# A change to a kernel

A Trainium2 kernel in raw Bass. Each change is traced through the code before it is run; then its result is given, and at the end why.

## The inputs

From the reference program:

~~~python
kernel_name = 'mk_decoder_preln_d1_seqx_r8_77fd4f'
~~~

The reference program's inputs, by name, type and shape:

~~~text
x: float32 [8, 128, 128]
ctx_1024: float32 [8, 128, 128]
mask_Bx1xSxS2_bk1: bool [8, 1, 128, 128]
L0_attn_Wq_w: float32 [128, 128]
L0_attn_Wq_b: float32 [128]
L0_attn_Wk_w: float32 [128, 128]
L0_attn_Wk_b: float32 [128]
L0_attn_Wv_w: float32 [128, 128]
L0_attn_Wv_b: float32 [128]
L0_attn_convq_w: float32 [128, 128, 3]
L0_attn_convq_b: float32 [128]
L0_attn_convk_w: float32 [128, 128, 3]
L0_attn_convk_b: float32 [128]
L0_attn_qproj_w: float32 [128, 256]
L0_attn_qproj_b: float32 [128]
L0_attn_kproj_w: float32 [128, 256]
L0_attn_kproj_b: float32 [128]
L0_attn_tau1_w: float32 [256, 1, 3]
L0_attn_tau1_b: float32 [256]
L0_attn_tau2_w: float32 [16, 256, 1]
L0_attn_tau2_b: float32 [16]
L0_attn_del1_w: float32 [256, 1, 3]
L0_attn_del1_b: float32 [256]
L0_attn_del2_w: float32 [16, 256, 1]
L0_attn_del2_b: float32 [16]
L0_attn_out_w: float32 [128, 128]
L0_attn_out_b: float32 [128]
L0_xattn_Wq: float32 [128, 128]
L0_xattn_bq: float32 [128]
L0_xattn_Wk: float32 [128, 128]
L0_xattn_bk: float32 [128]
L0_xattn_Wv: float32 [128, 128]
L0_xattn_bv: float32 [128]
L0_xattn_Wo: float32 [128, 128]
L0_xattn_bo: float32 [128]
L0_ffn_router_w: float32 [64, 128]
L0_ffn_e_bias: float32 [64]
L0_ffn_Wg: float32 [64, 128, 64]
L0_ffn_Wu: float32 [64, 128, 64]
L0_ffn_Wd: float32 [64, 64, 128]
L0_ffn_SWg: float32 [128, 128]
L0_ffn_SWu: float32 [128, 128]
L0_ffn_SWd: float32 [128, 128]
~~~

## The kernel

This version passes the check below. Parts that the changes do not touch are left out, as marked.

~~~python
from contextlib import ExitStack
import concourse.bass as bass
from concourse import mybir
F32 = mybir.dt.float32
F32R = mybir.dt.float32r
F16 = mybir.dt.float16
BF16 = mybir.dt.bfloat16
I32 = mybir.dt.int32
U8 = mybir.dt.uint8
ALU = mybir.AluOpType
ACT = mybir.ActivationFunctionType
AX = mybir.AxisListType
P = 128
B = 8
T = B * P
H, DK = 16, 8
G = 4
J = H // G
HALF = T // 2
E, I = 64, 64
PAIRS = E * I // P
GE = 8
TOP_GROUPS, TOP_K = 4, 8
# ... lines 24 to 30 stand in the diff
RING = 8
ROWS = 4
FIRST = RING - ROWS
BODY = 8
LOOPS = ((8, 2), (40, 3))
SCALE = DK ** -0.5
# ... lines 37 to 39 left out
PACK_A = dict(ident=P, woT=P, ones_rows=1, wqT=P, wkT=P, wvT=P, cq=3 * P, ck=3 * P, qp1T=P, qp2T=P, kp1T=P, kp2T=P,
              tau1=6, tau1b=2, del1=6, del1b=2, tau2T=32, del2T=32,
              bq=1, bk=1, cqb=1, ckb=1, qpb=1, kpb=1, tau2b=1, bv=P, bo=P, del2b=H)
PACK_B = dict(wq=P, wk=P, wv=P, wo=P, bq=1, bk=1, bv=P, bo=P, routerT=E, e_bias=E)
def columns(pack):
    at, out = 0, {}
    for name, n in pack.items():
        out[name] = (at, at + n)
        at += n
    return out, at
def decoder_layer(nc, x, ctxT, mask, pack_a, pack_b, w3, rowsd, outT):
    cols_a, n_a = columns(PACK_A)
    cols_b, n_b = columns(PACK_B)
    with ExitStack() as ctx:
        def sb(name, shape, dt=F32):
            return ctx.enter_context(nc.sbuf_tensor(name, shape, dt))
# ... lines 56 to 61 stand in the diff
        pb = sb("pb", [P, n_b])
        A = lambda name: pa[:, cols_a[name][0]:cols_a[name][1]]
        Bw = lambda name: pb[:, cols_b[name][0]:cols_b[name][1]]
        ident = A("ident")
        ring = sb("ring", [P, RING, 3, P])
# ... lines 67 to 85 left out
        probs = conv[:, :, :, :].rearrange("p a b t -> p (a b t)").rearrange("p (i j t) -> p i j t", i=8, j=J)
        tau2r = sb("tau2r", [P, 2, H, DK])
        edelta = sb("edelta", [P, B, H])
# ... lines 89 to 91 left out
        qhl = sb("qhl", [P, 2, B, P], F32R)
        khl = [sb(f"khl{n}", [P, 2, B, P], F32R) for n in range(2)]
        pick = sb("pick", [P, 4, G, P], F32R)
        qst = sb("qst", [P, G, B, P], F32R)
        kst = [sb(f"kst{n}", [P, G, B, P], F32R) for n in range(2)]
        kbd = sb("kbd", [P, 2, G, J, P], F32R)
        qbd = sb("qbd", [P, 2, G, J, P], F32R)
        vs = [sb(f"vs{n}", [P, B, H, DK + 1]) for n in range(2)]
        rawmax = sb("rawmax", [P, 2, G, J])
        negmax = sb("negmax", [P, P], F32R)
        key_rows = sb("key_rows", [P, G])
        on = sb("on", [P, H, DK])
        rec = sb("rec", [P, H])
        onT = sb("onT", [P, P])
        xhl = khl[1][:, :, :, :].rearrange("p a b t -> p a (b t)")
# ... lines 107 to 119 left out
        parts = kst[0][:, :, :, :].rearrange("p g b t -> p (g b) t")
        whigu, wlogu = (parts[:, 8 * i:8 * i + 8, :].rearrange("p (k m) c -> p k m c", k=4) for i in range(2))
        whid, wlod = (parts[:, 16 + 4 * i:20 + 4 * i, :] for i in range(2))
# ... lines 123 to 145 left out
        v_copied = sem("v_copied")
# ... lines 147 to 158 left out
        khi_ready = sem("khi_ready")
        klo_ready = sem("klo_ready")
        qhi_ready = sem("qhi_ready")
        qlo_ready = sem("qlo_ready")
        q_stacked = sem("q_stacked")
        k_stacked = sem("k_stacked")
# ... lines 165 to 170 stand in the diff
        kbd_first = sem("kbd_first")
        mask_ready = sem("mask_ready")
        const_ready = sem("const_ready")
        (scored, maxed, max_split, max_turned, qbd_high, qbd_ready, scoredT, exped, pv_done, o_copied, o_turned, normed,
         on_turned, on_copied, projected, residual) = (sem(n) for n in (
# ... lines 176 to 191 left out
        rows_ready = sem("rows_ready")
# ... lines 193 to 217 left out
        def normalise(eng, link, n, lo, hi, fused):
            v, y, a, vh = (nwt[:, i, lo:hi] for i in range(4))
            eng.wait_ge(stats_ready, B * n + hi)
            link(eng.tensor_scalar(v, mv[:, lo:hi, 1], EPS, None, ALU.add))
# ... lines 222 to 231 left out
            if n > 0:
                eng.wait_ge(xT_done, 2 * n - 1 + lo // 4)
            for b in range(lo, hi):
                eng.tensor_scalar(xn[:, b, :], xres[:, b, :], mv[:, b, 0:1], nwt[:, 1, b:b + 1],
                                  ALU.subtract, ALU.mult).then_inc(xn_ready, 1)
        def add_bias(eng, bias, lo, hi, done):
            eng.wait_ge(xn_ready, done)
            eng.tensor_tensor(xres[:, lo:hi, :], xres[:, lo:hi, :],
                              bias.unsqueeze(1).broadcast_to([P, hi - lo, P]), ALU.add).then_inc(bias_added, 1)
# ... lines 241 to 250 stand in the diff
            before = k // ROWS - 1 - (1 if k > PER_HALF and k % ROWS == PER_HALF % ROWS else 0)
            return 32 * (BODY // ROWS) * it + (32 * before + 32)
        def over_units(eng, body, last, first=0):
            n = first
# ... lines 255 to 262 left out
            for k in range(n, last):
                body(0, k)
        @block.sync
        def _(sp):
            sp.dma_start(xres[:, :, :], x.rearrange("(b p) d -> p b d", p=P)).then_inc(ld_x, 16)
            sp.dma_start(pa[:, 0:n_a], pack_a).then_inc(ld_a, 16)
            sp.dma_start(ctxs[:, :, :], ctxT.rearrange("p (b t) -> p b t", b=B)).then_inc(ld_ctx, 16)
            sp.dma_start(pb[:, :], pack_b).then_inc(ld_b, 16)
            sp.dma_start(masku[:, :, :], mask.rearrange("b q k -> q b k")).then_inc(ld_mask, 16)
# ... lines 272 to 285 stand in the diff
                    sp.wait_ge(wlogu_ready, n + (1 - RING))
                    sp.wait_ge(wlod_ready, n + (1 - RING))
                    src = w3v[:, pair, :, :] if isinstance(it, int) else w3v[:, bass.ds(pair, 1), :, :]\
                        .rearrange("p o m c -> p (o m) c")
                    sp.dma_start(ring[:, k % RING, :, :], src).then_inc(ld_w[k % RING], 16)
# ... lines 291 to 294 left out
                if kc != PER_HALF:
                    sp.wait_ge(gate_scaled, BODY * it + (kc + 1 - ROWS))
                    e0 = 2 * BODY * it + (2 * (kc - PER_HALF * c) - 2)
                    for r in range(2):
                        src = rowsd[c, bass.ds(e0 + r, 1), :] if not isinstance(it, int) else rowsd[c, e0 + r:e0 + r + 1, :]
                        sp.dma_start(spread[I * r:I * r + I, kc % ROWS, :, :].rearrange("p b t -> p (b t)"),
                                     src.broadcast_to([I, HALF])).then_inc(ld_c[kc % ROWS], 16)
            def rows_out(c):
                sp.wait_ge(rowsT_copied, c + 1)
                sp.dma_start(rowsd[c, :, :], coef_rows[:, c, :]).then_inc(rows_stored, 16)
                sp.wait_ge(rows_stored, 16 * (c + 1))
            rows_out(0)
            over_units(sp, load, UNITS + ROWS, RING)
            for c in range(2):
                sp.wait_ge(out_copied, c + 1)
                sp.dma_start(outT[:, HALF * c:HALF * c + HALF], outs[:, c, :]).then_inc(stored, 16)
            sp.wait_ge(stored, 32)
        @block.tensor
        def _(pe):
            def half(t, c, shift=1):
                return t[:, 4 * c:4 * c + 4, shift:shift + P]
            def mm(out, lhsT, rhs, start=True, stop=True):
                return pe.matmul(out, lhsT, rhs, start=start, stop=stop)
            def turn_inputs(n, c, out):
                for b in range(4 * c, 4 * c + 4):
                    pe.wait_ge(xn_ready, B * n + b + 1)
                    last = pe.transpose(out[:, P * (b % 4):P * (b % 4) + P], xn[:, b, :], ident)
                last.then_inc(xT_done, 1)
            def stack(out, m, hl, c, g, signal):
                mm(out[:, :], pick[:, m, g, :], hl[:, 0, 4 * c:4 * c + 4, :], True, False)
                mm(out[:, :], pick[:, m + 1, g, :], hl[:, 1, 4 * c:4 * c + 4, :], False, True).then_inc(signal, 1)
            pe.wait_ge(ld_a, 16)
            for n, (conv_w, proj, bias) in enumerate((("cq", "qp2T", "cqb"), ("ck", "kp2T", "ckb"))):
# ... lines 328 to 336 left out
            for c in range(2):
                pe.wait_ge(xT_copied, c + 1)
                mm(bank[5 + c][:, :], A("wqT"), half(xnT, c)).then_inc(in_done, 1)
            for c in range(2):
                mm(bank[7 - 7 * c][:, :], A("wkT"), half(xnT, c)).then_inc(in_done, 1)
            pe.wait_ge(fold_copied, 4)
            pe.wait_ge(in_copied, 2)
            for c in range(2):
                for k in range(3):
                    last = mm(bank[5 + c][:, :], foldq[:, k, :], half(qin, c, k), k == 0, k == 2)
                last.then_inc(q_done, 1)
            pe.wait_ge(gelu_done, 2)
            pe.wait_ge(const_ready, 1)
            for c in range(2):
                for r in range(2):
                    last = mm(bank[3 + c][:, :], tau2r[:, r, :, :], conv[:, r, 4 * c:4 * c + 4, :], r == 0, r == 1)
                last.then_inc(tau_done, 1)
            pe.wait_ge(in_copied, 4)
            for c in range(2):
                for k in range(3):
                    last = mm(bank[7 - 7 * c][:, :], foldk[:, k, :], half(kin, c, k), k == 0, k == 2)
                last.then_inc(k_done, 1)
            for c in range(2):
                mm(bank[1 + c][:, :], Bw("wk"), ctxs[:, 4 * c:4 * c + 4, :]).then_inc(k2_done, 1)
            def values(n, c, out):
                for b in range(4 * c, 4 * c + 4):
                    last = mm(out[:, P * (b % 4):P * (b % 4) + P], xnT[:, b, 1:1 + P] if n == 0 else ctxs[:, b, :],
                              A("wvT") if n == 0 else Bw("wv"))
                last.then_inc(v_done, 1)
            pe.wait_ge(picks_ready, 1)
            pe.wait_ge(q_ready, 2)
            pe.wait_ge(khi_ready, 2)
            pe.wait_ge(qlo_ready, 1)
            pe.wait_ge(klo_ready, 2)
            for g in range(G):
                wait(pe, qst_ready, g - 1)
                stack(bank[5 + g % 2], 0, qhl, 0, g, q_stacked)
                wait(pe, kst_ready, g - 1)
                stack(bank[7 - 7 * (g % 2)], 2, khl[0], 0, g, k_stacked)
            pe.wait_ge(tau_ready, 2)
            pe.wait_ge(gelu_done, 4)
            d0 = cols_a["del2T"][0]
            for b in range(B):
                for r in range(2):
# ... lines 381 to 406 stand in the diff
                if g == 0 and s == 0:
                    pe.wait_ge(kbd_first_high, 1)
# ... lines 409 to 418 stand in the diff
                    pe.matmul(out[:, :].rearrange("p (g k) -> p g k", g=J), identb[:, :],
                              maskb[:, b, :].unsqueeze(1).broadcast_to([P, J, P]), start=True, stop=False)
                mm(out[:, :], qst[:, g, b, :], kbd[:, s % 2, g, :, :], n == 0, True).then_inc(scored, 1)
            def turn_max(s):
                wait(pe, qbd_high, s)
                wait(pe, qbd_ready, s)
                wait(pe, qst_odd, {8: 2, 12: 4}.get(s, 0))
                pe.matmul(bank[5][:, :], identr[:, :], qst[:, :, s % B, :], start=True, stop=False,
                          skip_group_check=True)
                pe.wait_ge(max_split, s + 1)
                pe.matmul(bank[5][:, :].rearrange("p (g t) -> p g t", g=G), negmax[:, :],
                          identr[:, :].unsqueeze(1).broadcast_to([P, G, P]), start=False, stop=True,
                          skip_group_check=True).then_inc(max_turned, 1)
            def scoresT(s, g):
# ... lines 433 to 437 left out
                wait(pe, exped, i - 1)
                out = bank[2 + i % 2]
                if n == 1:
                    pe.matmul(out[:, :].rearrange("p (g q) -> p g q", g=J), maskb[:, b, :],
                              identb[:, :].unsqueeze(1).broadcast_to([P, J, P]), start=True, stop=False)
                mm(out[:, :], kst[n][:, g, b, :], qbd[:, s % 2, g, :, :], n == 0, True).then_inc(scoredT, 1)
            def pv(s, g):
                i = G * s + g
                pe.wait_ge(exped, i + 1)
                if g == 0:
                    wait(pe, o_copied, s)
                for j in range(J):
                    last = mm(bank[4][32 * j:32 * j + DK + 1, P * g:P * g + P], vs[s // B][:, s % B, J * g + j, :],
                              probs[:, i % 8, j, :])
                last.then_inc(pv_done, 1)
            def turn_out(s):
                pe.wait_ge(o_copied, s + 1)
                wait(pe, residual, s)
                for g in range(G):
                    last = pe.transpose(bank[6][:, P * g:P * g + P], oT[:, g, :], ident)
                last.then_inc(o_turned, 1)
            def turn_on(s):
                pe.wait_ge(normed, s + 1)
                pe.transpose(bank[6][:, 0:P], on[:, :, :].rearrange("p h d -> p (h d)"), ident)\
                    .then_inc(on_turned, 1)
            def project(s):
# ... lines 464 to 471 stand in the diff
                mm(bank[7][:, :], Bw("wq"), half(xnT, c)).then_inc(q_done, 1)
# ... lines 473 to 479 stand in the diff
            r0, r1 = cols_b["routerT"]
            def router_scores(c, out):
                pe.wait_ge(x3T_ready, c + 1)
                for b in range(4 * c, 4 * c + 4):
                    last = mm(out[:, E * (b % 4):E * (b % 4) + E], xnT[:, b, 1:1 + P], pb[:, r0:r1])
                last.then_inc(logits_done, 1)
            pe.wait_ge(kst_ready, G)
            pe.wait_ge(klo_ready, 3)
            pe.wait_ge(khi_ready, 3)
            scores(0, 0)
            scores(0, 1)
            pe.wait_ge(qst_ready, G)
            for c in range(2):
                values(0, c, bank[6 - 2 * c])
            scores(0, 2)
            scores(0, 3)
            for s in range(STEPS + 1):
                now, ahead = s < STEPS, s + 1 < STEPS
                inputs, making = {6: 0, 10: 1}.get(s), {7: 0, 11: 1}.get(s)
                early = ahead and making is None
                if early:
                    scores(s + 1, 0)
                if now:
# ... lines 503 to 509 stand in the diff
                    pe.wait_ge(xhi_ready, 1)
                    router_scores(0, bank[7])
                if s >= 2 and now:
                    project(s - 2)
                if s == 0:
                    pe.wait_ge(klo_ready, 4)
                    pe.wait_ge(khi_ready, 4)
                    pe.wait_ge(delta_sum, 1)
                if s == 1:
                    pe.wait_ge(v_copied, 1)
# ... lines 520 to 523 left out
                if s >= 1:
                    pv(s - 1, 0)
                    pv(s - 1, 1)
                    if early:
                        scores(s + 1, 2)
                    pv(s - 1, 2)
                    pv(s - 1, 3)
                    if not now:
# ... lines 532 to 538 stand in the diff
                if early:
# ... lines 540 to 546 stand in the diff
                if now:
                    scoresT(s, 2)
                if making is not None:
                    scores(s + 1, 0)
                    second_stack(making, 2)
                    scores(s + 1, 1)
                if now:
                    scoresT(s, 3)
                if making is not None:
                    second_stack(making, 3)
                if making is not None:
                    turn_out(s - 1)
# ... lines 559 to 565 stand in the diff
                    turn_inputs(2, 0, bank[7])
                if 1 <= s < STEPS:
                    turn_on(s - 1)
            def accumulate_residual(b):
                pe.wait_ge(residual, B + b + 1)
                pe.matmul(bank[b // 4][:, P * (b % 4):P * (b % 4) + P], xres[:, b, :], ident,
                          start=(b % 4 == 0), stop=False, skip_group_check=True)
            def products(it, k, of=(0, 1)):
# ... lines 574 to 576 left out
                for m in of:
                    freed = gate_scaled if isinstance(it, int) and n - 2 < FIRST else h_done
                    out, signal, used = ((bank[2 + p], gate_done, gate_scaled), (bank[4 + p], up_done, freed))[m]
                    wait(pe, used, n + (-1))
# ... lines 581 to 583 left out
            def turn_coefficients(c):
                pe.wait_ge(coef_ready, c + 1)
                for b in range(4):
                    last = pe.transpose(bank[6 - 5 * c][0:E, P * b:P * b + P], coef[:, b, :], ident)
                last.then_inc(rowsT_done, 1)
# ... lines 589 to 599 left out
            def unit(it, k):
# ... lines 601 to 623 left out
                if peeled and 1 <= n < FIRST:
                    wait(pe, h_done, n - 1)
# ... lines 626 to 652 left out
        def _(act):
            def half(t, c, shift=0):
                return t[:, 4 * c:4 * c + 4, shift:shift + P]
            def four(b):
                return bank[b][:, :].rearrange("p (b t) -> p b t", b=4)
            def copy_inputs(n, c, b):
                act.wait_ge(xT_done, 2 * n + c + 1)
                act.activation(half(xnT, c, 1), four(b), ACT.Copy).then_inc(xT_copied, 1)
# ... lines 661 to 673 left out
            def biased(dst, n, bias, banks):
                for c in range(2):
                    act.wait_ge(in_done, 2 * n + c + 1)
                    act.activation(half(dst, c, 1), four(banks[c]), ACT.Identity, bias=A(bias)).then_inc(in_copied, 1)
            def high_keys(n, c, b, bias):
                act.activation(half(khl[n][:, 0, :, :], c), four(b), ACT.Identity, bias=bias).then_inc(khi_ready, 1)
            def stacked_keys(n, c, g, b=7):
                act.wait_ge(k_stacked, G * (2 * n + c) + g + 1)
                act.activation(half(kst[n][:, g, :, :], c), four(b), ACT.Identity,
                               bias=key_rows[:, g:g + 1]).then_inc(kst_ready, 1)
# ... lines 684 to 691 left out
            for c in range(2):
                act.wait_ge(tau_done, c + 1)
                act.activation(half(tauT, c), four(3 + c), ACT.Sigmoid, bias=A("tau2b")).then_inc(tau_ready, 1)
            def high_queries(c):
                act.wait_ge(q_ready, c + 1)
                act.activation(half(qhl[:, 0, :, :], c), half(qc, c), ACT.Copy).then_inc(qhi_ready, 1)
# ... lines 698 to 707 left out
            for g in range(G):
                stacked_keys(0, 0, g, 7 - 7 * (g % 2))
            act.wait_ge(rows_ready, 3)
            act.wait_ge(kst_ready, G)
            for j in range(2):
                r = slice(32 * j, 32 * j + 32)
                last = act.activation(kbd[r, 0, :, j, :], kst[0][r, :, 0, :].bitcast(F32), ACT.Copy)
            last.then_inc(kbd_first_high, 1)
# ... lines 716 to 720 left out
            def copy_o(s):
                act.wait_ge(pv_done, G * s + G)
                wait(act, o_turned, s)
                act.activation(oT[:, :, :].rearrange("p g t -> p (g t)"), bank[4][:, :], ACT.Copy)\
                    .then_inc(o_copied, 1)
            def copy_on(s):
                act.wait_ge(on_turned, s + 1)
                wait(act, projected, s)
                act.activation(onT[:, :], bank[6][:, 0:P], ACT.Copy).then_inc(on_copied, 1)
            def exponential(s, g):
                i = G * s + g
                act.wait_ge(scoredT, i + 1)
                wait(act, pv_done, i - 7)
                act.activation(probs[:, i % 8, :, :].rearrange("p j t -> p (j t)"), bank[2 + i % 2][:, :],
                               ACT.Exp, scale=SCALE).then_inc(exped, 1)
# ... lines 736 to 742 stand in the diff
                last.then_inc(qbd_high, 1)
            def expert_inputs(c, b):
                act.wait_ge(xT_done, 4 + c + 1)
                act.activation(half(xnT, c, 1), four(b), ACT.Copy).then_inc(x3T_ready, 1)
                act.activation(xhl[:, 0, HALF * c:HALF * c + HALF].rearrange("p (b t) -> p b t", b=4),
                               four(b), ACT.Copy).then_inc(xhi_ready, 1)
# ... lines 749 to 751 left out
                               ACT.Sigmoid).then_inc(scores_ready, 1)
            def high_gate_up(it, k):
                act.wait_ge(ld_w[k % RING], loaded(it, k))
                act.activation(whigu[:, k % 4, :, :], ring[:, k % RING, 0:2, :], ACT.Copy).then_inc(whigu_ready, 1)
            def high_down(it, k):
                act.wait_ge(ld_w[k % RING], loaded(it, k))
                act.activation(whid[:, k % 4, :], ring[:, k % RING, 2, :], ACT.Copy).then_inc(whid_ready, 1)
# ... lines 759 to 778 stand in the diff
                        .then_inc(qhi_ready, 1)
                if s == STEPS - 1:
                    act.wait_ge(logits_done, 1)
                    act.activation(sc[:, 0:HB, :], bank[7][:, 0:HE].rearrange("p (b e) -> p b e", b=HB), ACT.Exp,
# ... lines 783 to 793 stand in the diff
                    exponential(s, 2)
                if making is not None:
# ... lines 796 to 802 stand in the diff
                    expert_inputs(0, 7)
                if s >= 1:
                    copy_on(s - 1)
            def unit(it, k):
# ... lines 807 to 809 left out
                out = sg[:, 4 * p:4 * p + 4, :] if peeled and n < FIRST else four(2 + p)
                act.activation(out, four(2 + p), ACT.Silu).then_inc(silu_done, 1)
                if not peeled or FIRST - 2 <= n < UNITS - 2:
                    wait(act, up_done, n + (-1))
                    high_gate_up(it, k + 2)
                if not peeled or n >= FIRST:
                    wait(act, down_done, n + (-3))
# ... lines 817 to 830 left out
            def copy_rows(c, b):
                act.wait_ge(rowsT_done, c + 1)
                act.activation(coef_rows[:, c, :], bank[b][0:E, :], ACT.Copy).then_inc(rowsT_copied, 1)
            def high_product(it, k):
                act.wait_ge(h_done, BODY * it + (k + 1))
                wait(act, down_done, BODY * it + (k - 3))
                act.activation(hhi[:, k % 4, :].rearrange("p (b t) -> p b t", b=4), hx[k % 4],
                               ACT.Copy).then_inc(hhi_ready, 1)
            over_units(act, unit, UNITS)
            for c in range(2):
                act.wait_ge(down_done, PER_HALF * (c + 1))
                act.activation(outs[:, c, :], bank[c][:, :], ACT.Copy).then_inc(out_copied, 1)
        @block.vector
        def _(dve):
# ... lines 845 to 848 left out
            def half(t, c, shift=0):
                return t[:, 4 * c:4 * c + 4, shift:shift + P]
            def four(b):
                return bank[b][:, :].rearrange("p (b t) -> p b t", b=4)
# ... lines 853 to 862 left out
            dve.tensor_copy(tau2r[:, :, :, :].rearrange("p r h d -> p (r h) d"),
                            pa[:, t0:t0 + 2 * H].unsqueeze(2).broadcast_to([P, 2 * H, DK])).then_inc(const_ready, 1)
            for n, (dst, proj) in enumerate(((foldq, "qp1T"), (foldk, "kp1T"))):
# ... lines 866 to 868 left out
            for n, bias in enumerate(("qpb", "kpb")):
# ... lines 870 to 879 left out
            dve.wait_ge(xT_copied, 2)
            later_taps(0, "tau1")
            later_taps(1, "del1")
            dve.tensor_reduce(key_rows[:, :].unsqueeze(2).unsqueeze(3),
# ... lines 884 to 893 stand in the diff
            steps[0] += 2
            def values(n, c, bias, b0):
                dve.wait_ge(v_done, 2 * n + c + 1)
                for b in range(4 * c, 4 * c + 4):
                    last = dve.tensor_tensor(
                        vs[n][:, b, :, 0:DK],
                        bank[b0][:, P * (b % 4):P * (b % 4) + P].rearrange("p (h d) -> p h d", h=H),
                        bias.rearrange("p (h d) -> p h d", h=H), ALU.add)
                last.then_inc(v_copied, 1)
            for c in range(2):
                dve.wait_ge(q_done, c + 1)
                dve.wait_ge(tau_ready, c + 1)
                dve.scalar_tensor_tensor(out=half(qc, c), in0=four(5 + c), scalar=foldb[:, 0:1], in1=half(tauT, c),
                                         op0=ALU.add, op1=ALU.mult).then_inc(q_ready, 1)
            def low_queries(n, c):
                dve.wait_ge(qhi_ready, 2 * n + c + 1)
                dve.tensor_tensor(half(qhl[:, 1, :, :], c), half(qc, c), half(qhl[:, 0, :, :], c).bitcast(F32),
                                  ALU.subtract).then_inc(qlo_ready, 1)
            def low_keys(n, c, b, bias):
                dve.wait_ge(khi_ready, 2 * n + c + 1)
                dve.scalar_tensor_tensor(out=half(khl[n][:, 1, :, :], c), in0=four(b), scalar=bias,
                                         in1=half(khl[n][:, 0, :, :], c).bitcast(F32), op0=ALU.add,
                                         op1=ALU.subtract).then_inc(klo_ready, 1)
# ... lines 917 to 922 left out
            for g in range(G):
                dve.wait_ge(q_stacked, g + 1)
                dve.tensor_copy(half(qst[:, g, :, :], 0), four(5 + g % 2)).then_inc(qst_ready, 1)
            low_keys(1, 1, 2, Bw("bk"))
            dve.wait_ge(kst_ready, G)
            for j in range(2, J):
                r = slice(32 * j, 32 * j + 32)
                last = dve.tensor_copy(kbd[r, 0, :, j, :], kst[0][r, :, 0, :].bitcast(F32))
            last.then_inc(kbd_first, 1)
            low_queries(0, 1)
            def maximum(s, g):
                i = G * s + g
                dve.wait_ge(scored, i + 1)
                dve.tensor_reduce(rawmax[:, s % 2, g, :].unsqueeze(2), bank[i % 2][:, :].rearrange("p (j k) -> p j k", j=J),
                                  AX.X, ALU.max, negate=True).then_inc(maxed, 1)
            def split_max(s):
                dve.wait_ge(maxed, G * s + G)
                wait(dve, max_turned, s)
                cols = negmax[:, :].rearrange("p (j m c) -> p m j c", j=J, c=2)[:, 0:G, :, :]
                link(dve.tensor_copy(cols[:, :, :, 0:1], rawmax[:, s % 2, :, :].unsqueeze(3)))
                dve.tensor_tensor(cols[:, :, :, 1:2], rawmax[:, s % 2, :, :].unsqueeze(3),
                                  cols[:, :, :, 0:1].bitcast(F32), ALU.subtract).then_inc(max_split, 1)
# ... lines 945 to 951 stand in the diff
            def norm(s):
                dve.wait_ge(o_turned, s + 1)
                o = bank[6][:, :].rearrange("p (h c) -> p h c", h=H)
                link(dve.reciprocal(rec[:, :].unsqueeze(2), o[:, :, DK:DK + 1]))
                wait(dve, on_turned, s)
                dve.tensor_tensor(on[:, :, :], o[:, :, 0:DK], rec[:, :].unsqueeze(2).broadcast_to([P, H, DK]),
# ... lines 958 to 986 left out
            def score_with_bias(c):
                dve.wait_ge(scores_ready, c + 1)
                link(dve.tensor_tensor(sfc[:, :, :, :].rearrange("p b g e -> p b (g e)"), sc[:, half_of(c), :],
                                       Bw("e_bias").unsqueeze(1).broadcast_to([P, HB, E]), ALU.add))
# ... lines 991 to 994 left out
            def later_round(i):
                hi, lo = (a4, b4) if i == 0 else (rounds[0][1][0], rounds[0][1][3])
                width, (nh, t1, t2, nl) = rounds[i]
                note(dve.tensor_tensor(t1, hi[:, :, 0:width], hi[:, :, width:2 * width], ALU.min))
                note(dve.tensor_tensor(t2, lo[:, :, 0:width], lo[:, :, width:2 * width], ALU.max))
                link(dve.tensor_tensor(nh, hi[:, :, 0:width], hi[:, :, width:2 * width], ALU.max))
                link(dve.tensor_tensor(nl, t1, t2, ALU.max))
            def last_round():
                later_round(1)
                hi, lo = rounds[1][1][0], rounds[1][1][3]
                link(dve.tensor_tensor(gs, hi[:, :, 0].rearrange("p (b g) -> p b g", g=GE),
                                       lo[:, :, 0].rearrange("p (b g) -> p b g", g=GE), ALU.add))
# ... lines 1007 to 1010 left out
            def compare_groups(c):
                other = gs.unsqueeze(2).broadcast_to([P, HB, GE, GE])
                own = gs.unsqueeze(3).broadcast_to([P, HB, GE, GE])
                note(dve.tensor_tensor(gcmp[:, 0, :, :, :], other, own, ALU.is_gt))
                link(dve.tensor_tensor(gcmp[:, 1, :, :, :], other, own, ALU.is_equal))
            def rank_groups(c):
                dve.wait_ge(ones_ready, 3 + GE)
                lowb = low[:, :, :].rearrange("p g f -> p (g f)").unsqueeze(1).broadcast_to([P, HB, GE * GE])
                link(dve.tensor_tensor(f2(2), f2(1), lowb, ALU.mult))
                link(dve.tensor_tensor(f2(0), f2(0), f2(2), ALU.add))
            def mask_groups(c):
                link(dve.tensor_reduce(rank, gcmp[:, 0, :, :, :].rearrange("p b g f -> p (b g) f"), AX.X, ALU.add))
                link(dve.scalar_tensor_tensor(out=masked[:, :, :].rearrange("p b (g e) -> p (b g) e", g=GE),
                                              in0=rank.unsqueeze(2).broadcast_to([P, NG, E // GE]),
# ... lines 1025 to 1034 left out
            def keep_scores(c):
                wait(dve, rowsT_done, c)
# ... lines 1037 to 1039 left out
                link(dve.tensor_reduce(wsum, coef[:, :, :], AX.X, ALU.add))
                link(dve.tensor_scalar(wsum, wsum, 1e-20, None, ALU.add))
                link(dve.reciprocal(wsum, wsum))
            def coefficients(c):
                dve.scalar_tensor_tensor(out=coef[:, :, :], in0=coef[:, :, :], scalar=ROUTE_SCALE,
                                         in1=wsum.unsqueeze(2).broadcast_to([P, HB, E]), op0=ALU.mult,
                                         op1=ALU.mult).then_inc(coef_ready, 1)
            def second_stacked(c, g):
                dve.wait_ge(q_stacked, G * (2 + c) + g + 1)
                dve.tensor_copy(half(qst[:, g, :, :], c), four(5)).then_inc(qst_odd, 1)
            dve.wait_ge(rows_ready, 3)
            dve.wait_ge(ones_ready, 3)
            dve.wait_ge(delta_done, 1)
            dve.tensor_tensor(edelta[:, :, :], bank[3][:, 0:B * H].rearrange("p (b h) -> p b h", b=B),
                              A("del2b").unsqueeze(1).broadcast_to([P, B, H]), ALU.add).then_inc(delta_sum, 1)
            maximum(0, 0)
            maximum(0, 1)
            values(0, 0, A("bv"), 6)
            maximum(0, 2)
            maximum(0, 3)
            values(0, 1, A("bv"), 4)
            dve.wait_ge(v_copied, 2)
            dve.memset(bank[4][:, :], 0.0).then_inc(bank4_zeroed, 1)
            for s in range(STEPS + 1):
# ... lines 1064 to 1073 left out
                if s in (2, 3):
                    values(1, s - 2, Bw("bv"), 7)
                if ahead and not early:
                    c = 0 if s == 7 else 1
                    dve.wait_ge(qhi_ready, 3 + c)
                    dve.scalar_tensor_tensor(out=half(qhl[:, 1, :, :], c), in0=four(7), scalar=Bw("bq"),
                                             in1=half(qhl[:, 0, :, :], c).bitcast(F32), op0=ALU.add,
                                             op1=ALU.subtract).then_inc(qlo_ready, 1)
# ... lines 1082 to 1086 left out
                elif ahead:
# ... lines 1088 to 1108 left out
            def early_product(n):
# ... lines 1110 to 1112 left out
                dve.tensor_tensor(hx[n], sg[:, 4 * p:4 * p + 4, :], four(4 + p), ALU.mult).then_inc(gate_scaled, 1)
# ... lines 1114 to 1116 left out
            def early_coefficients(n):
                dve.wait_ge(gate_scaled, n + 1)
                dve.wait_ge(coefb_done, n)
                dve.tensor_tensor(hx[n], hx[n], four(6 + n % 2), ALU.mult).then_inc(h_done, 1)
# ... lines 1121 to 1132 left out
            def scale_gate(it, k):
                n, p = BODY * it + k, k % 2
                peeled = isinstance(it, int)
                gate, out = four(2 + p), scaled[:, 4 * p:4 * p + 4, :]
# ... lines 1137 to 1142 left out
            def unit(it, k):
# ... lines 1144 to 1148 left out
                wait(dve, hlo_ready, n + (-3))
                dve.tensor_tensor(hx[k % 4], scaled[:, 4 * p:4 * p + 4, :], four(4 + p), ALU.mult).then_inc(h_done, 1)
# ... lines 1151 to 1169 left out
        def _(pool):
            for t in (xnT, qin, kin):
                pool.memset(t[:, :, 0:1], 0.0).then_inc(pads_ready, 1)
                pool.memset(t[:, :, P + 1:P + 2], 0.0).then_inc(pads_ready, 1)
            pool.memset(kbd[:, :, :, :, :].bitcast(F32), 0.0).then_inc(rows_ready, 1)
            pool.memset(pick[:, :, :, :].bitcast(F32), 0.0).then_inc(rows_ready, 1)
            for v in vs:
# ... lines 1177 to 1182 stand in the diff
                pool.memset(low[:, g, 0:g], 1.0).then_inc(ones_ready, 1)
            pool.wait_ge(ld_a, 16)
            add_bias(pool, A("bo"), 0, B, B)
            pool.wait_ge(ld_mask, 16)
            pool.tensor_scalar(maskb[:, :, :], masku[:, :, :], MASKED, None, ALU.mult).then_inc(mask_ready, 1)
            link, steps = chain(pool, pool_step)
            pool.wait_ge(delta_ready, 2)
            pool.wait_ge(v_copied, 2)
# ... lines 1191 to 1196 stand in the diff
            pool.tensor_copy(sel[:, :, :], ident[0:E, 0:SPREAD].unsqueeze(2).broadcast_to([E, SPREAD, I])).then_inc(sel_ready, 1)
            pool.wait_ge(sel_ready, 1)
            pool.wait_ge(ld_b, 16)
            for c in range(2):
                normalise(pool, link, 1, 4 * c, 4 * c + 4, False)
# ... lines 1202 to 1236 left out
def kernel(**inputs):
# ... lines 1238 to 1245 left out
    row = lambda v: np.broadcast_to(v.reshape(1, -1), (P, v.size))
    taps = lambda w: w.transpose(0, 2, 1).reshape(P, 3 * P)
    second = lambda w: w.reshape(H, P, 2).transpose(1, 2, 0).reshape(P, 2 * H)
    part_a = dict(
        ident=np.eye(P, dtype=np.float32),
        ones_rows=col(np.float32(np.arange(P) % 32 < 2)), wqT=att("Wq_w").T, wkT=att("Wk_w").T, wvT=att("Wv_w").T,
        cq=taps(att("convq_w")), ck=taps(att("convk_w")),
        qp1T=att("qproj_w")[:, :P].T, qp2T=att("qproj_w")[:, P:].T,
        kp1T=att("kproj_w")[:, :P].T, kp2T=att("kproj_w")[:, P:].T,
# ... lines 1255 to 1259 left out
        tau2b=col(np.broadcast_to(att("tau2_b").reshape(H, 1), (H, DK))),
        woT=att("out_w").T, bv=row(att("Wv_b")), bo=row(att("out_b")), del2b=row(att("del2_b")))
    part_b = dict(wq=xat("Wq"), wk=xat("Wk"), wv=xat("Wv"), wo=xat("Wo"), bq=col(xat("bq")), bk=col(xat("bk")),
                  bv=row(xat("bv")), bo=row(xat("bo")), routerT=ffn("router_w").T, e_bias=row(ffn("e_bias")))
# ... lines 1264 to 1266 left out
    arrays = {
        "x": a["x"].reshape(T, P),
        "ctxT": a["ctx_1024"].reshape(T, P).T,
# ... lines 1270 to 1272 left out
        "w3": np.stack([gate, up, down], axis=2).reshape(P, (PAIRS + 1) * 3 * P),
# ... lines 1274 to 1276 left out
    args = [nc.dram_tensor(k, v.shape, mybir.dt.from_np(v.dtype), kind="ExternalInput").ap() for k, v in arrays.items()]
    outT = nc.dram_tensor("outT", (P, T), F32, kind="ExternalOutput").ap()
    rowsd = nc.dram_tensor("coefficient_rows", (2, E, HALF), F32, kind="Internal").ap()
    decoder_layer(nc, *args, rowsd, outT)
    r = run_bass_kernel_spmd(nc, [arrays], core_ids=[0])
    return np.ascontiguousarray(np.asarray(r.results[0]["outT"]).T).reshape(B, P, P)
~~~

## The check

Each version is built for the chip and then run in the instruction-level simulator with its race detector on. The run must end, and the outputs must be finite and agree with the reference within bounds. A version can fail by a data race, a semaphore race, a deadlock, NaN or inf, wrong values, a read of memory that it has not written, or a refusal by the build. The simulator fills memory that was never written with NaN and refuses most reads of bytes that still belong to an earlier tile.

## Change 1, to the kernel above

~~~diff
--- before.py
+++ after.py
@@ -24,7 +24,8 @@
 ROUTE_SCALE = 2.5
 EPS = 1e-5
 STEPS = 2 * B
-S_HI, S_MID, S_LO = 2 * G, 2 * G + DK, 2 * G + 2 * DK
+S_MAX = 2 * G
+Q_PARTS, K_PARTS = (0, 1, 0), (0, 0, 1)
 PER_HALF = PAIRS + 1
 UNITS = 2 * PER_HALF
 LAG = 3
@@ -56,6 +57,7 @@
         def sem(name):
             return ctx.enter_context(nc.semaphore(name))
         bank = [ctx.enter_context(nc.psum_tensor(f"bank{i}", [P, 512], F32)) for i in range(8)]
+        split_rows = nc.dram_tensor("split_rows", (3, P, 3, T), F32, kind="Internal").ap()
         kept = cols_a["ones_rows"][1]
         SPREAD = 2 * FIRST - 2
         pa = sb("pa", [P, max(n_a, kept + SPREAD * I)])
@@ -165,6 +167,10 @@
         qst_ready = sem("qst_ready")
         qst_odd = sem("qst_odd")
         kst_ready = sem("kst_ready")
+        kst_filled = sem("kst_filled")
+        qst_cleared = sem("qst_cleared")
+        rows_put = [sem(f"rows_put{i}") for i in range(3)]
+        rows_got = [sem(f"rows_got{i}") for i in range(3)]
         kbd_ready = [sem(f"kbd_ready{i}") for i in range(2)]
         picks_ready = sem("picks_ready")
         kbd_first_high = sem("kbd_first_high")
@@ -241,10 +247,6 @@
         def wait(eng, signal, value):
             if not isinstance(value, int) or value > 0:
                 eng.wait_ge(signal, value)
-        LATER = [(what, 0, 1, g) for g in range(G) for what in "qk"] + [("k", 1, c, g) for c in range(2) for g in range(G)]
-        LATER[8:8], LATER[11:11] = [("v", 1, 0, 0)], [("v", 1, 1, 0)]
-        PLACES = [(0, 0), (0, 1), (0, 2), (0, 3), (1, 0), (1, 1), (1, 2), (1, 3), (2, 0), (2, 1), (2, 3),
-                  (3, 0), (3, 1), (3, 3), (4, 0), (4, 3), (5, 0), (5, 3)]
         def loaded(it, k):
             return 16 * it + (16 * (k // RING) + 16)
         def spread_in(it, k):
@@ -272,14 +274,57 @@
             w3v = w3.rearrange("p (n m c) -> p n m c", m=3, c=P)
             for pair in range(RING):
                 sp.dma_start(ring[:, pair, :, :], w3v[:, pair, :, :]).then_inc(ld_w[pair], 16)
+            def put_rows(i, hl, first, parts):
+                for m, a in enumerate(parts):
+                    sp.dma_start(split_rows[i, :, m, P * first:T],
+                                 hl[:, a, first:B, :].bitcast(F32).rearrange("p b t -> p (b t)")).then_inc(rows_put[i], 16)
+            def get_rows(i, st, lo, hi, quarters):
+                src = split_rows[i].rearrange("(g j d) m t -> j (d m) g t", g=G, j=J)
+                for j in quarters:
+                    sp.dma_start(st[32 * j + S_MAX:32 * j + 32, :, lo:hi, :].bitcast(F32).rearrange("p g b t -> p g (b t)"),
+                                 src[j, :, :, P * lo:P * hi]).then_inc(rows_got[i], 16)
+            def move_rows(s):
+                if s == 1:
+                    sp.wait_ge(khi_ready, 2)
+                    sp.wait_ge(klo_ready, 2)
+                    put_rows(0, khl[0], 4, K_PARTS)
+                if s == 2:
+                    sp.wait_ge(qhi_ready, 2)
+                    sp.wait_ge(qlo_ready, 2)
+                    put_rows(1, qhl, 4, Q_PARTS)
+                    sp.wait_ge(rows_put[0], 48)
+                    sp.wait_ge(kst_filled, 1)
+                    get_rows(0, kst[0], 4, B, range(J))
+                if s == 3:
+                    sp.wait_ge(rows_put[1], 48)
+                    sp.wait_ge(qst_cleared, 1)
+                    get_rows(1, qst, 4, B, range(J))
+                if s == 4:
+                    sp.wait_ge(khi_ready, 4)
+                    sp.wait_ge(klo_ready, 4)
+                    put_rows(2, khl[1], 0, K_PARTS)
+                if s == 5:
+                    sp.wait_ge(rows_put[2], 48)
+                    sp.wait_ge(kst_filled, 2)
+                    get_rows(2, kst[1], 0, 4, range(J))
+                if s == 6:
+                    get_rows(2, kst[1], 4, B, range(2))
+                if s == 7:
+                    get_rows(2, kst[1], 4, B, range(2, J))
             sp.wait_ge(rows_ready, 3)
             for s in range(1, STEPS):
                 n, b = s // B, s % B
-                sp.wait_ge(kst_ready, G * (2 * n + b // 4 + 1))
+                if s < 4:
+                    sp.wait_ge(kst_ready, G)
+                elif s < B:
+                    sp.wait_ge(rows_got[0], 64)
+                else:
+                    sp.wait_ge(rows_got[2], 64 * (b // 4 + 1))
                 wait(sp, scored, G * (s - 1))
                 for j in range(J):
                     sp.dma_start(kbd[32 * j:32 * j + 32, s % 2, :, j, :].bitcast(F32),
                                  kst[n][32 * j:32 * j + 32, :, b, :].bitcast(F32)).then_inc(kbd_ready[s % 2], 16)
+                move_rows(s)
             def load(it, k):
                 n, pair = BODY * it + k, BODY * it + k % PER_HALF
                 if not isinstance(it, int) or n < UNITS:
@@ -381,26 +426,9 @@
                     last = mm(bank[3][:, H * b:H * b + H], conv[:, 2 + r, b, :], pa[:, d0 + H * r:d0 + H * r + H],
                               r == 0, r == 1)
             last.then_inc(delta_done, 1)
-            def later_stack(what, n, c, g):
-                i = LATER.index((what, n, c, g))
-                if i == 0:
-                    pe.wait_ge(qlo_ready, 2)
-                    pe.wait_ge(klo_ready, 4)
-                else:
-                    what_, n_, c_, g_ = LATER[i - 1]
-                    if what_ == "v":
-                        pe.wait_ge(v_copied, 2 * n_ + c_ + 1)
-                    else:
-                        pe.wait_ge(qst_ready if what_ == "q" else kst_ready, G * (2 * n_ + c_) + g_ + 1)
-                if what == "v":
-                    values(n, c, bank[7])
-                elif what == "q":
-                    stack(bank[7], 0, qhl, c, g, q_stacked)
-                else:
-                    stack(bank[7], 2, khl[n], c, g, k_stacked)
-            def later(s, place):
-                if (s, place) in PLACES:
-                    later_stack(*LATER[PLACES.index((s, place))])
+            def second_values(c):
+                wait(pe, v_copied, 2 * c + 1)
+                values(1, c, bank[7])
             def scores(s, g):
                 n, b = s // B, s % B
                 i = G * s + g
@@ -409,10 +437,10 @@
                     pe.wait_ge(kbd_first, 1)
                 elif g == 0:
                     pe.wait_ge(kbd_ready[s % 2], 16 * J * ((s + 1) // 2))
-                    if n == 0:
-                        pe.wait_ge(qst_ready, G * (b // 4 + 1))
+                    if s == 4:
+                        pe.wait_ge(rows_got[1], 64)
                 if n == 1 and b % 4 == 0:
-                    pe.wait_ge(qst_odd if g % 2 else qst_ready, (0 if g % 2 else 2 * G) + 2 * (b // 4) + g // 2 + 1)
+                    pe.wait_ge(qst_odd if g % 2 else qst_ready, (0 if g % 2 else G) + 2 * (b // 4) + g // 2 + 1)
                 wait(pe, maxed, i - 1)
                 out = bank[i % 2]
                 if n == 1:
@@ -464,8 +492,8 @@
                 pe.wait_ge(on_copied, s + 1)
                 mm(bank[6][:, P:2 * P], onT[:, :], A("woT") if s < B else Bw("wo")).then_inc(projected, 1)
             def second_inputs(c):
-                pe.wait_ge(kst_ready, 4 * G)
-                pe.wait_ge(qst_ready, 2 * G + 2 * c)
+                pe.wait_ge(v_copied, 4)
+                pe.wait_ge(qst_ready, G + 2 * c)
                 turn_inputs(1, c, bank[7])
             def second_queries(c):
                 pe.wait_ge(xT_copied, 3 + c)
@@ -473,7 +501,7 @@
             def second_stack(c, g):
                 pe.wait_ge(qlo_ready, 3 + c)
                 if g == 2:
-                    pe.wait_ge(qst_ready, 2 * G + 2 * c + 1)
+                    pe.wait_ge(qst_ready, G + 2 * c + 1)
                 if g == 3:
                     pe.wait_ge(qst_odd, 2 * c + 1)
                 stack(bank[7 - 2 * (g % 2)], 0, qhl, c, g, q_stacked)
@@ -503,7 +531,8 @@
                     turn_max(s)
                 if early:
                     scores(s + 1, 1)
-                later(s, 0)
+                if s in (2, 3):
+                    second_values(s - 2)
                 if making is not None:
                     second_queries(making)
                 if s == STEPS - 1:
@@ -532,7 +561,6 @@
                         project(s - 2)
                 elif early:
                     scores(s + 1, 2)
-                later(s, 1)
                 if now:
                     scoresT(s, 0)
                     scoresT(s, 1)
@@ -540,7 +568,6 @@
                     scores(s + 1, 3)
                 if s >= 1 and making is None:
                     turn_out(s - 1)
-                later(s, 2)
                 if making is not None:
                     second_stack(making, 0)
                     second_stack(making, 1)
@@ -559,7 +586,6 @@
                 if making is not None:
                     scores(s + 1, 2)
                     scores(s + 1, 3)
-                later(s, 3)
                 if inputs is not None:
                     second_inputs(inputs)
                 if s == STEPS - 2:
@@ -736,7 +762,7 @@
             def queries_with_max(s):
                 act.wait_ge(max_turned, s + 1)
                 wait(act, scoredT, G * (s - 1))
-                for j in range(2):
+                for j in range(J - 1 if s < B else 2):
                     r = slice(32 * j, 32 * j + 32)
                     last = act.activation(qbd[r, s % 2, :, j, :], bank[5][r, :].rearrange("p (g t) -> p g t", g=G),
                                           ACT.Copy)
@@ -759,20 +785,10 @@
             def second_stacked(c, g):
                 act.wait_ge(q_stacked, G * (2 + c) + g + 1)
                 act.activation(half(qst[:, g, :, :], c), four(7), ACT.Copy).then_inc(qst_ready, 1)
-            def later_stacked(what, n, c, g):
-                if what == "q":
-                    act.wait_ge(q_stacked, G * c + g + 1)
-                    act.activation(half(qst[:, g, :, :], c), four(7), ACT.Copy).then_inc(qst_ready, 1)
-                elif what == "k":
-                    stacked_keys(n, c, g)
-            def later(s, place):
-                if (s, place) in PLACES:
-                    later_stacked(*LATER[PLACES.index((s, place))])
             for s in range(STEPS + 1):
                 inputs, making = {6: 0, 10: 1}.get(s), {7: 0, 11: 1}.get(s)
                 if s < STEPS:
                     queries_with_max(s)
-                later(s, 0)
                 if making is not None:
                     act.wait_ge(q_done, 3 + making)
                     act.activation(half(qhl[:, 0, :, :], making), four(7), ACT.Identity, bias=Bw("bq"))\
@@ -783,11 +799,9 @@
                                    scale=-1.0).then_inc(scores_ready, 1)
                 if s >= 1:
                     copy_o(s - 1)
-                later(s, 1)
                 if s < STEPS:
                     exponential(s, 0)
                     exponential(s, 1)
-                later(s, 2)
                 if making is not None:
                     second_stacked(making, 0)
                 if s < STEPS:
@@ -796,7 +810,6 @@
                     second_stacked(making, 2)
                 if s < STEPS:
                     exponential(s, 3)
-                later(s, 3)
                 if inputs is not None:
                     copy_inputs(1, inputs, 7)
                 if s == STEPS - 2:
@@ -884,10 +897,12 @@
                               ident.rearrange("p (j m c) -> p m j c", j=J, c=2)[:, 0:G, :, :], AX.XY, ALU.add)\
                 .then_inc(dve_step, 1)
             steps[0] += 1
-            for m, at in ((0, S_HI), (0, S_LO), (1, S_MID), (2, S_HI), (2, S_MID), (3, S_LO)):
-                rows = pick[:, m, :, :].rearrange("p g r -> p (g r)").rearrange("p (h r) -> p h r", h=H)
-                dve.wait_ge(rows_ready, 3)
-                last = dve.tensor_copy(rows[:, :, at:at + DK], ident.rearrange("p (h d) -> p h d", h=H))
+            for at in range(3):
+                for m in (Q_PARTS[at], 2 + K_PARTS[at]):
+                    rows = pick[:, m, :, :].rearrange("p g r -> p (g r)").rearrange("p (h r) -> p h r", h=H)
+                    dve.wait_ge(rows_ready, 3)
+                    last = dve.tensor_copy(rows[:, :, S_MAX:32].rearrange("p h (d a) -> p h a d", a=3)[:, :, at, :],
+                                           ident.rearrange("p (h d) -> p h d", h=H))
             last.then_inc(picks_ready, 1)
             dve.tensor_copy(identb[:, :], ident).then_inc(dve_step, 1)
             dve.tensor_copy(identr[:, :], ident).then_inc(dve_step, 1)
@@ -945,7 +960,7 @@
             def queries_with_max(s):
                 dve.wait_ge(max_turned, s + 1)
                 wait(dve, scoredT, G * (s - 1))
-                for j in range(2, J):
+                for j in range(J - 1 if s < B else 2, J):
                     r = slice(32 * j, 32 * j + 32)
                     last = dve.tensor_copy(qbd[r, s % 2, :, j, :], bank[5][r, :].rearrange("p (g t) -> p g t", g=G))
                 last.then_inc(qbd_ready, 1)
@@ -1177,6 +1192,7 @@
                 pool.memset(v[:, :, :, DK:DK + 1], 1.0).then_inc(ones_ready, 1)
             pool.memset(negmax[:, :].bitcast(F32), 0.0).then_inc(ones_ready, 1)
             pool.memset(qbd[:, :, :, :, :].bitcast(F32), 0.0).then_inc(rows_ready, 1)
+            pool.memset(qst[:, :, 4:B, :].bitcast(F32), 0.0).then_inc(qst_cleared, 1)
             pool.memset(low[:, :, :], 0.0).then_inc(ones_ready, 1)
             pool.wait_ge(ones_ready, 4)
             for g in range(1, GE):
@@ -1191,6 +1207,10 @@
             v0 = vs[0][:, :, :, :].rearrange("p b h d -> p (b h) d")
             pool.tensor_tensor(v0, v0, edelta[:, :, :].rearrange("p b h -> p (b h)").unsqueeze(2)
                                .broadcast_to([P, B * H, DK + 1]), ALU.mult).then_inc(values_scaled, 1)
+            pool.wait_ge(picks_ready, 1)
+            for n, first in ((0, 4), (1, 0)):
+                pool.tensor_copy(kst[n][:, :, first:B, :].rearrange("p g b t -> p g (b t)"),
+                                 key_rows[:, :].unsqueeze(2).broadcast_to([P, G, T - P * first])).then_inc(kst_filled, 1)
             pool.wait_ge(exped, G)
             pool.wait_ge(qbd_ready, 1)
             pool.wait_ge(bias_added, 1)
~~~

### Trace

1. The hunks, in order.
 - Constants: `S_MAX = 8`, `Q_PARTS`, `K_PARTS` replace `S_HI`, `S_MID`, `S_LO`.
 - New DRAM tensor `split_rows` (3, 128, 3, 1024).
 - New semaphores `kst_filled`, `qst_cleared`, `rows_put[3]`, `rows_got[3]`.
 - `LATER` and `PLACES` go.
 - SP: `put_rows`, `get_rows`, `move_rows`, and new waits before the `kbd` DMAs.
 - PE: `later_stack` goes, `second_values` arrives; `scores`, `second_inputs`, `second_stack` count `qst_ready` from G instead of 2G.
 - ACT: `later_stacked` goes; `queries_with_max` takes three quarters when s < 8, and DVE one.
 - DVE: `pick` columns are interleaved by three.
 - Pool: memset of `qst` half 1, `key_rows` copied into `kst[0]` half 1 and all of `kst[1]`.

2. Row layout. `pick` column 32j + 8 + 3d + a takes element d of head (g, j), part a. DRAM row order `j (d m) g t` gives 24 rows, index 3d + m, into partitions 32j+8 to 32j+31. The merge (d m) has strides 3T and T with m of size 3, so it is uniform. Both sides have shape [24, 4, 128·(hi−lo)]. The three products are hi·hi, lo·hi and hi·lo, the same set as before. This closes.

3. Rows 0 to 7 of each quarter. Do they have a writer? For q the picks leave zero there, and `pool.memset(qst[:, :, 4:B, :]...)` writes zero for half 1, waited by `sp.wait_ge(qst_cleared, 1)`. For k, ACT added `key_rows` as a bias, and the Pool copy now supplies it; `kst_filled` 1 and 2 are waited before `get_rows`. `key_rows` is produced earlier in DVE's queue than the copy that raises `picks_ready`, and the Trainium skill's ScalarE and VectorE queues are strict FIFO. Lines 107 to 119, where other names may alias `kst[1]`, are left out.

4. DRAM round trip. `put_rows` raises `rows_put[i]` by 3·16 = 48, and each `get_rows` call group follows a wait for 48. Each i has its own semaphore, so the s = 2 wait on `rows_put[0]` cannot be met by `put_rows(1)`. Closed by the array of semaphores.

5. First block on PE. `scores(4, 0)` waits `rows_got[1]` for 64, four DMAs, and `turn_max(4)` follows it in PE order. For k, SP waits `rows_got[0]` 64 before the `kbd` DMAs of s = 4, and PE waits `kbd_ready`. Both close.

6. Second block k rows. At s = 5 four DMAs raise `rows_got[2]`, total 64; at s = 6 two more, 96; at s = 7 two more, 128. The first wait on it is at s = 8: `sp.wait_ge(rows_got[2], 64 * (b // 4 + 1))` = 64. Does anything make the first four land before the later four are issued? SP waits only `scored` in between, and PE's scores of s < 8 do not read `kst[1]`. So all eight may be in flight when 64 is asked for. The Trainium skill's "DMA: Bandwidth & Descriptors" page warns that increments of two in-flight DMAs on one semaphore can fill each other's count. This is a possible semaphore race; it stays open as a finding.

7. Bank 7 for `second_values`. At s = 2 PE waits `v_copied` 1 and runs `values(1, 0, bank[7])`; at s = 3 it waits 3. The prologue's use of bank 7 was drained under `pe.wait_ge(kst_ready, G)`. `second_inputs` waits `v_copied` 4. Closed.

8. Count `qst_ready`. Prologue: DVE raises it 4 times. The removed later stacks raised it 4 more, hence the old base 2G = 8. ACT's `second_stacked` raises it for g = 0 and 2 of each half. New base G = 4: `second_inputs(0)` waits 4, `second_stack(0, 2)` waits 5, `scores(8, 0)` waits 5. These agree with the new number of increments.

9. Count `q_stacked`, the partner of that signal. Increments in the old code: `stack(bank[5 + g % 2], 0, qhl, 0, g, q_stacked)` four times, then the `"q"` entries of `LATER` four times, 8 before any second stack. In the new code only the prologue's four remain, since the `later_stack` line `stack(bank[7], 0, qhl, c, g, q_stacked)` is removed. `stack` for keys raises `k_stacked`.

10. Readers of `q_stacked`. ACT: `act.wait_ge(q_stacked, G * (2 + c) + g + 1)` is a context line in the diff, unchanged. DVE: `dve.wait_ge(q_stacked, G * (2 + c) + g + 1)` in `second_stacked` is also unchanged. For c = 0, g = 0 ACT asks for 9, and for g = 1 DVE asks for 10.

11. The trip at s = 7, `making` = 0, on PE. `second_stack(0, 0)` brings `q_stacked` to 5, `second_stack(0, 1)` to 6. Next come `scoresT(7, 2)`, `scores(8, 0)` and then `second_stack(0, 2)`. `scores(8, 0)` has `pe.wait_ge(qst_ready, G + 0 + 0 + 1)` = 5. `qst_ready` is 4; the fifth comes from ACT's `second_stacked(0, 0)`, which waits for `q_stacked` 9. Only PE raises `q_stacked`, and it stands at 6. Could another increment reach 9? Even with all of half 0 stacked the count would be 8, and after half 1 it would be 12, but those lie behind PE's own wait. The cycle PE → ACT → PE is closed on every schedule.

12. Does anything mask this? ACT at s = 7 calls `second_stacked(making, 0)` after `exponential(7, 1)`, both before `exponential(7, 2)`, so ACT halts there. DVE would halt too at 10. The left-out lines are untouched by the diff, and the removed places were the only changed source of `q_stacked`.

13. Remaining places. `kst_ready` now ends at 4, and its visible waits are G: `sp.wait_ge(kst_ready, G)` for s < 4, and PE's and DVE's prologue. `queries_with_max` on ACT with range(3) and DVE with range(3, 4) when s < 8 covers all four quarters, and both signals still fire once per s. These close.

14. Weighing. The wait of step 6 depends on DMA completion order and may be reported around SP's s = 8 iteration, which SP can reach before PE halts. The stall of step 11 is certain on every schedule: `q_stacked` reaches 6 where 9 is asked, since the base 2G was lowered for `qst_ready` but not for `q_stacked`. The forecast is a deadlock in step 7 of the attention loop, with a semaphore race on `rows_got[2]` as the runner-up.

Verdict before the run: it deadlocks (chance of passing: 2 in 100).

### Result

The version failed with a semaphore race.

~~~text
SemaphoreRace: SP (I-145) waits for semaphore $156 rows_got2 >= 64, which can be met by SP (I-124) (incremented it to 16), SP (I-125) (incremented it to 32), SP (I-126) (incremented it to 48), SP (I-127) (incremented it to 64) and also by SP (I-134) (incremented it to 80), SP (I-135) (incremented it to 96), SP (I-142) (incremented it to 112), SP (I-143) (incremented it to 128): on hardware the wait may pass after either.
~~~

## Trying a fix

Step 6 holds: `rows_got2` >= 64 in I-145 counts I-124 to I-127, while I-134, I-135, I-142 and I-143 may fill it. A wait for 64 before the `s == 6` group orders them. Steps 9 to 11 also hold, so both `q_stacked` bases become `1 + c`.

~~~diff
--- before.py
+++ after.py
@@ -309,4 +309,5 @@
                     get_rows(2, kst[1], 0, 4, range(J))
                 if s == 6:
+                    sp.wait_ge(rows_got[2], 64)
                     get_rows(2, kst[1], 4, B, range(2))
                 if s == 7:
@@ -784,5 +785,5 @@
                 act.activation(whid[:, k % 4, :], ring[:, k % RING, 2, :], ACT.Copy).then_inc(whid_ready, 1)
             def second_stacked(c, g):
-                act.wait_ge(q_stacked, G * (2 + c) + g + 1)
+                act.wait_ge(q_stacked, G * (1 + c) + g + 1)
                 act.activation(half(qst[:, g, :, :], c), four(7), ACT.Copy).then_inc(qst_ready, 1)
             for s in range(STEPS + 1):
@@ -1061,5 +1062,5 @@
                                          op1=ALU.mult).then_inc(coef_ready, 1)
             def second_stacked(c, g):
-                dve.wait_ge(q_stacked, G * (2 + c) + g + 1)
+                dve.wait_ge(q_stacked, G * (1 + c) + g + 1)
                 dve.tensor_copy(half(qst[:, g, :, :], c), four(5)).then_inc(qst_odd, 1)
             dve.wait_ge(rows_ready, 3)
~~~

The four later increments of `rows_got[2]` now follow the four that a wait for 64 counts, and the wait for 128 counts all eight. The new wait needs only DMAs already issued. `q_stacked` stands at 4 before the second block, so its readers ask for 5 to 12, which PE supplies. The remaining risk is a hidden overlap of `kst[1]` or `qst` with names in left-out lines; the printed orders close, so passing is likelier. Chance of passing: 80 in 100.

The patched version passed the check.

The run confirms that the patched version, not run on a chip, passes. It does not prove the `q_stacked` lines alone, since no run had only the race cured. The patch cures the fault: the later increments of `rows_got[2]` now follow the four that the wait for 64 counts. It gives up the overlap of the `s == 5` group with the later groups. The forecast's risk in `kst[1]` and `qst` was a guess at left-out lines.

## Why change 1 failed

The rule comes from the message and from the Trainium skill's "DMA: Bandwidth & Descriptors" page: DMAs in flight on one semaphore can fill each other's count. A wait for a partial total is safe where the uncounted increments are ordered after that wait, or after the increments that it counts. Before the change SP waited there on `kst_ready`, which ACT raised by compute instructions in its strict FIFO queue.

The second fault's rule: a base that counts removed increments must fall in every reader of that signal.

A chip could be harmed (not run): the `kbd` DMAs of s = 8 could copy bytes of `kst[1]` that have not landed.

The trace in hindsight. Step 6 found the reported fault with the right numbers, but called it "possible", and step 14 ranked it below the stall as one "which SP can reach before PE halts". The order was not traced. SP's s = 7 iteration waits for `rows_got[0]` at 64, already met since s = 4, and for `wait(sp, scored, G * (s - 1))` = 24, supplied by `scores(5, 3)` in PE's iteration s = 4. Step 6's "SP waits only `scored` in between" leaves out that `rows_got[0]` wait, which orders nothing on `rows_got[2]`. Step 13's list of `kst_ready` waits leaves out ACT's wait for G and PE's `wait(pe, kst_ready, g - 1)`, both of which the prologue's four increments supply. The s = 8 wait on `rows_got[2]` comes before that iteration's `scored` wait. Step 11 also missed that `scores(8, 0)` first waits `kbd_ready[0]` for 16·4·4 = 256, whose last 64 come from DMAs behind that wait of SP. So the ambiguous wait is always reached before the hang can close.

The second fault looks real by the printed counts: ACT asks `q_stacked` for 9 where PE has raised it to 6. No run shows it. The patched version does not have it: both `second_stacked` functions now use `G * (1 + c) + g + 1`, which gives 5 for ACT and 6 for DVE.

To carry over. When a change counts several groups of DMAs on one semaphore and waits for a partial total, check that every DMA which that wait does not count is issued after it, or after a wait for all those that it counts. With two faults, trace which engine reaches its faulty wait first; a certain hang later does not outrank an ambiguous wait that always comes earlier.
